# A change to a kernel

A Trainium2 kernel in raw Bass. Each change is traced through the code before it is run; then its result is given, and at the end why.

## The inputs

The reference program's inputs, by name, type and shape:

~~~text
L0_attn_a_x: float32 [4, 512, 256]
L0_attn_a_w_qkv: float32 [256, 768]
L0_attn_a_w_out: float32 [256, 256]
L0_attn_a_ln_scale: float32 [16]
L0_attn_a_ln_bias: float32 [16]
L0_attn_b_Wq: float32 [256, 256]
L0_attn_b_Wk: float32 [256, 256]
L0_attn_b_Wv: float32 [256, 256]
L0_attn_b_Wo: float32 [256, 256]
L0_ffn_router_w: float32 [32, 256]
L0_ffn_expert_bias: float32 [32]
L0_ffn_gate_w: float32 [32, 128, 256]
L0_ffn_up_w: float32 [32, 128, 256]
L0_ffn_down_w: float32 [32, 256, 128]
L0_ffn_shared_gate_w: float32 [128, 256]
L0_ffn_shared_up_w: float32 [128, 256]
L0_ffn_shared_down_w: float32 [256, 128]
~~~

## The kernel

This version passes the check below. Parts that the changes do not touch are left out, as marked.

~~~python
from contextlib import ExitStack
import numpy as np
import concourse.bass as bass
from concourse import mybir
F32 = mybir.dt.float32
BF16 = mybir.dt.bfloat16
I32 = mybir.dt.int32
U32 = mybir.dt.uint32
ALU = mybir.AluOpType
ACT = mybir.ActivationFunctionType
AX = mybir.AxisListType
P = 128
D = 256
NB, T = 4, 512
TJ = T // P
NT = NB * TJ
H, HD = 16, 16
HG = H // 4
QK = 2 * H * HD
EPS = 1e-5
E, I, K = 32, 128, 4
CLIP = 7.0
MASKED = -3.0e38
PARTS = 6
KS = PARTS * HD
Q_PARTS = {"h": (0, 2, 5), "m": (1, 3), "l": (4,)}
K_PARTS = {"h": (0, 1, 4), "m": (2, 3), "l": (5,)}
UNITS = [(0, 0, 0, 256, True), (0, 1, 128, 128, True),
         (1, 0, 0, 256, False), (1, 1, 0, 256, False), (1, 2, 0, 256, True), (1, 3, 128, 128, True)]
NU = len(UNITS)
SLOT = P
REG = T * NB + P
ROW = D + 2 * K
MT = NT * K + E
FAR = float(1 << 17)
NRES = NT * P * K
C_ID, C_KEEP, C_COS, C_SIN, C_IOTA, C_RES, C_LT, C_MASK, C_MASKT = range(9)
C_COLS = [P, P, TJ * HD, TJ * HD, E + 16 + 1 + 1, NT * K, P, P, P]
C_AT = [sum(C_COLS[:i]) for i in range(len(C_COLS) + 1)]
C_KEPT = C_AT[C_LT]
# ... lines 41 to 62 left out
def wait(eng, sem, n):
    if not isinstance(n, int) or n > 0:
        eng.wait_ge(sem, n)
class Count:
    def __init__(self, sem, base=0, per=None):
        self.sem, self.base, self.per, self.n = sem, base, per, 0
    def next(self):
        self.n += 1
        return self.base + self.n
    def close(self):
        assert self.per is None or self.n == self.per, (self.n, self.per)
def inverse_root(v, y, t, x, done):
    v.reciprocal(y[:, :], y[:, :]).then_inc(done, 1)
    v.wait_ge(done, 1)
    v.tensor_tensor(t[:, :], y[:, :], y[:, :], ALU.mult).then_inc(done, 1)
    v.wait_ge(done, 2)
    v.tensor_tensor(t[:, :], t[:, :], x, ALU.mult).then_inc(done, 1)
    v.wait_ge(done, 3)
    v.tensor_scalar(t[:, :], t[:, :], -0.5, 1.5, ALU.mult, ALU.add).then_inc(done, 1)
    v.wait_ge(done, 4)
    v.tensor_tensor(y[:, :], y[:, :], t[:, :], ALU.mult).then_inc(done, 1)
def attention(nc, sb, rotary, w_qkv, w_out, ln):
    X, ps, const = sb["X"], sb["ps"], sb["const"]
# ... lines 86 to 90 left out
    KR = KS if rotary else KS + 3
    tag = "a" if rotary else "b"
    sems = []
    with ExitStack() as ctx:
        def buf(name, shape, dt=F32):
            return ctx.enter_context(nc.sbuf_tensor(f"{name}_{tag}_sb", shape, dt))
        def sem(name):
            sems.append(nc.alloc_semaphore(f"{name}_{tag}"))
            return sems[-1]
# ... lines 100 to 158 left out
        NUB = HG * NU
        NMB = TJ * H // 2
        NQ = 2 * HG
        SLOTS = NUB
        BEHIND = 3 if rotary else 2
        GAP = 3 if rotary else 4
        AT_NORM, AT_TURN, AT_X, AT_VALUES, AT_PROJECT, AT_READ = (0, 1, 2, 3, 3, 4) if rotary else range(6)
        if rotary:
            AT_ADD, AT_CENTRE, AT_SQUARE, AT_VAR, AT_STD, AT_DIVIDE, AT_SCALE, AT_HIGH, AT_REST, AT_MID, AT_LOW = (
                range(5, 16))
        else:
            AT_HIGH, AT_REST, AT_MID, AT_LOW = range(6, 10)
        LATE = max(0, GAP * (TJ - 1) + AT_LOW + 1 - SLOTS)
        def stage(t, at):
            j, off = divmod(t - at, GAP)
            return [j] if off == 0 and 0 <= j < TJ else []
        def parts(t, which, s):
            return t[:, which, :, s * HD:(s + 1) * HD]
        def evac_stack(act, b, j):
            act.wait_ge(stQ_psum, TJ * b + j + 1)
            act.activation(st[0:KS, 0, :, j * P:(j + 1) * P],
                           stackT[0:KS, 0:2, :].rearrange("p g (h n) -> p (g h) n", n=P), ACT.Copy).then_inc(stA_ready, 1)
        def evac_out(act, b, c):
            last = NU * (c // 2) + (2 if c % 2 == 0 else NU)
            act.wait_ge(pv_done, NUB * b + last)
            if c >= 2:
                act.wait_ge(o_psum, NQ * b + c - 1)
            act.activation(oT[:, c % 2, :], oacc, ACT.Copy).then_inc(oT_ready, 1)
# ... lines 187 to 199 left out
        def turn_out(pe, b, c):
            pe.wait_ge(oT_ready, NQ * b + c + 1)
            if c >= 1:
                pe.wait_ge(o_read, NQ * b + c)
            elif not rotary:
                pe.wait_ge(nmT_ready, b + 1)
            for i in range(2):
                mm = pe.transpose(misc[:, i * P:(i + 1) * P],
                                  oT[:, c % 2, i * P:(i + 1) * P], ident)
            mm.then_inc(o_psum, 1)
        def rotate(v, b, j):
            v.wait_ge(qkv_psum, TJ * b + j + 1)
            src = p_qk.rearrange("p (h s d) -> p h s d", s=2, d=HD // 2)
            dst = tmp[:, j % 2, :].rearrange("p (h s d) -> p h s d", s=2, d=HD // 2)
            s8 = sin[:, j, :].rearrange("p (s d) -> p s d", s=2)
            for s in range(2):
                v.tensor_tensor(dst[:, :, s, :], src[:, :, 1 - s, :], s8[:, s:s + 1, :].broadcast_to((P, 2 * H, HD // 2)),
                                ALU.mult)
            v.tensor_tensor(qk[:, j, :].rearrange("p (h d) -> p h d", d=HD), p_qk.rearrange("p (h d) -> p h d", d=HD),
                            cos[:, j:j + 1, :].broadcast_to((P, 2 * H, HD)), ALU.mult).then_inc(rot_parts, 1)
        def normalise(v, b, c, own):
            v.wait_ge(o_psum, NQ * b + c + 1)
            o = misc.rearrange("p (i h d) -> p i h d", i=2, d=32)
            wait(v, o_read, NQ * b + c)
            r = rec[:, :].rearrange("p (i h o) -> p i h o", i=2, o=1)
            v.reciprocal(r, o[:, :, :, HD:HD + 1]).then_inc(dve_done, 1)
            v.wait_ge(dve_done, own.next())
            g, qc = c // 2, c % 2
            zz = z[:, 2 * qc:2 * qc + 2, 4 * HD * g:4 * HD * (g + 1)].rearrange("p i (h d) -> p i h d", d=HD)
            v.tensor_tensor(zz, o[:, :, :, 0:HD], r.broadcast_to((P, 2, 4, HD)), ALU.mult).then_inc(o_read, 1)
        block = ctx.enter_context(nc.Block())
        @block.sync
        def _(sp):
            sp.dma_start(wqkv[:, :, :], w_qkv.rearrange("(c p) n -> p c n", p=P)).then_inc(w_in, 16)
            sp.dma_start(wout[:, :, :], w_out.rearrange("(c p) n -> p c n", p=P)).then_inc(w_in, 16)
            sp.dma_start(lnv[:, :, :], ln).then_inc(w_in, 16)
            if not rotary:
                def batch(b):
                    sp.wait_ge(nmT_ready, b + 1)
                    sp.dma_start(sb["max_d"], nmT[:, :]).then_inc(max_out, 16)
                    sp.wait_ge(max_out, 16 * b + 16)
                    sp.dma_start(st[KS:KR, 0, :, :], sb["max_d"].rearrange("(a h) t -> a h t", a=3)).then_inc(max_rows, 16)
                batch(0)
                with sp.Fori(1, NB) as b:
                    batch(b)
                sp.wait_ge(max_rows, 16 * NB)
        @block.gpsimd
        def _(pool):
            pool.memset(Vs[:, :, :, HD:HD + 1], 1.0).then_inc(v_ones, 1)
            pool.memset(Vs[:, :, :, HD + 1:32], 0.0).then_inc(v_ones, 1)
            if not rotary:
                pool.memset(nms[:, :, :, :], 0.0).then_inc(v_ones, 1)
                pool.wait_ge(v_ones, 3)
                pool.memset(st[KS:KR, 1, :, :], 1.0).then_inc(v_ones, 1)
            pool.wait_ge(v_ones, 2 if rotary else 4)
            pool.wait_ge(w_in, 48)
            PER = TJ if rotary else 0
            def add_rotated(b, j):
                pool.wait_ge(rot_parts, TJ * b + j + 1)
                pool.tensor_tensor(qk[:, j, :], qk[:, j, :], tmp[:, j % 2, :], ALU.add).then_inc(rotated, 1)
            def subtract_high(b, j):
                v = qk[:, j, :].rearrange("p (w h d) -> p w h d", w=2, d=HD)
                pool.wait_ge(hi_ready, TJ * b + j + 1)
                pool.tensor_tensor(v, v, stk[:, j, :, :, 0:HD], ALU.subtract).then_inc(rest_ready, 1)
            def subtract_middle(b, j):
                v = qk[:, j, :].rearrange("p (w h d) -> p w h d", w=2, d=HD)
                pool.wait_ge(rest_ready, TJ * b + j + 1)
                pool.wait_ge(mid_ready, TJ * b + j + 1)
                for w, at in ((0, Q_PARTS), (1, K_PARTS)):
                    pool.tensor_tensor(parts(stk[:, j], w, at["l"][0]), v[:, w], parts(stk[:, j], w, at["m"][0]),
                                       ALU.subtract).then_inc(lo_ready, 1)
            def scale_and_bias(b, j, own):
                pool.wait_ge(scaled, TJ * b + j + 1)
                v = qk[:, j, :].rearrange("p (h d) -> p h d", d=HD)
                pool.tensor_tensor(v, v, lnv[:, 0:1, :].broadcast_to((P, 2 * H, HD)), ALU.mult).then_inc(pool_done, 1)
                pool.wait_ge(pool_done, own.next())
                pool.tensor_tensor(v, v, lnv[:, 1:2, :].broadcast_to((P, 2 * H, HD)), ALU.add).then_inc(normed, 1)
            def prepare(b, t, own):
                if rotary:
                    for j in stage(t, AT_ADD):
                        add_rotated(b, j)
                    for j in stage(t, AT_SCALE):
                        scale_and_bias(b, j, own)
                for j in stage(t, AT_REST):
                    subtract_high(b, j)
                for j in stage(t, AT_LOW):
                    subtract_middle(b, j)
# ... lines 287 to 310 left out
        def _(act):
            act.wait_ge(stats_ready, 1)
            act.activation(rstd[:, :], mv[:, :, 1], ACT.Sqrt).then_inc(std0_ready, 1)
            def transposed_x(b, j):
                act.wait_ge(xT_psum, TJ * b + j + 1)
                wait(act, qkv_psum, TJ * b + j)
                act.activation(xT[:, :], p_xT.rearrange("p (c n) -> p c n", c=2), ACT.Copy).then_inc(xT_ready, 1)
            def values(b, j):
                act.wait_ge(v_psum, TJ * b + j + 1)
                if j == 0:
                    wait(act, vs_ready, b)
                act.activation(v_next[:, j, :], p_v, ACT.Copy).then_inc(v_ready, 1)
            def move_values(b):
                wait(act, pv_done, NUB * b)
                act.wait_ge(v_ready, TJ * b + TJ)
                act.activation(Vs[:, :, :, 0:HD], v_next[:, :, :].rearrange("p j (h d) -> p j h d", d=HD), ACT.Copy
                               ).then_inc(vs_ready, 1)
            def high(b, j):
                act.wait_ge(normed if rotary else qk_read, TJ * b + j + 1)
                wait(act, stK_psum, TJ * (b - 1) + j + 1)
                v = qk[:, j, :].rearrange("p (w h d) -> p w h d", w=2, d=HD)
                act.activation(stk[:, j, :, :, 0:HD], v, ACT.Copy).then_inc(hi_ready, 1)
            def middle(b, j):
                v = qk[:, j, :].rearrange("p (w h d) -> p w h d", w=2, d=HD)
                act.wait_ge(rest_ready, TJ * b + j + 1)
                act.activation(parts(stk[:, j], 0, Q_PARTS["m"][0]), v[:, 0], ACT.Copy)
                act.activation(parts(stk[:, j], 1, K_PARTS["m"][0]), v[:, 1], ACT.Copy).then_inc(mid_ready, 1)
# ... lines 338 to 399 left out
        def _(pe):
# ... lines 401 to 403 left out
            def turn_x(b, j):
                pe.wait_ge(xn_ready, TJ * b + j + 1)
                wait(pe, v_ready, TJ * b + j)
                if j == 0:
                    wait(pe, zT_ready, TJ * (b - 1))
                for c in range(2):
                    mm = pe.transpose(p_xT[:, c * P:(c + 1) * P], xn[:, c * P:(c + 1) * P], ident)
                mm.then_inc(xT_psum, 1)
            def project_v(b, j):
                pe.wait_ge(xT_ready, TJ * b + j + 1)
                for c in range(2):
                    mm = pe.matmul(p_v, xT[:, c, :], wqkv[:, c, QK:], start=(c == 0), stop=(c == 1))
                mm.then_inc(v_psum, 1)
            def project_qk(b, j):
                wait(pe, rot_parts if rotary else qk_read, TJ * b + j)
                for c in range(2):
                    mm = pe.matmul(p_qk, xT[:, c, :], wqkv[:, c, 0:QK], start=(c == 0), stop=(c == 1))
                mm.then_inc(qkv_psum, 1)
            def prepare(b, t):
                for j in stage(t, AT_TURN):
                    turn_x(b, j)
                for j in stage(t, AT_VALUES):
                    project_v(b, j)
                for j in stage(t, AT_PROJECT):
                    project_qk(b, j)
            def transpose_stack(b, j):
                pe.wait_ge(stack_ready, TJ * b + j + 1)
                pe.wait_ge(lo_ready, 2 * (TJ * b + j + 1))
                if j == 0:
                    wait(pe, s_read if rotary else p_ready, NUB * b)
                for w, evacuated, done in ((0, stA_ready, stQ_psum), (1, stD_ready, stK_psum)):
                    wait(pe, evacuated, TJ * b + j)
                    for h in range(H):
                        mm = pe.transpose(stackT[0:KS, 2 * w + h // 8, (h % 8) * P:(h % 8 + 1) * P],
                                          stk[:, j, w, h, :], ident_bf[:, :])
                    mm.then_inc(done, 1)
            def turn(b, more):
# ... lines 441 to 468 left out
                for g in range(HG):
                    for n, (qc, mt, off, w, diag) in enumerate(UNITS):
                        u += 1
                        if u > 2:
                            pe.wait_ge(s_read if rotary else p_ready, NUB * b + u - 2)
                        for i in range(4):
                            h = 4 * g + i
# ... lines 476 to 490 left out
                for j in range(TJ):
# ... lines 492 to 494 left out
                    elif more:
                        pe.wait_ge(v_ready, TJ * b + 2 * TJ)
                        pe.wait_ge(rot_parts if rotary else qk_read, TJ * b + 2 * TJ)
                    for c in range(2):
                        mm = pe.transpose(p_zT[j % 2][:, c * P:(c + 1) * P], z[:, j, c * P:(c + 1) * P], ident)
# ... lines 500 to 517 left out
        def _(v):
# ... lines 519 to 528 left out
            PER = NQ + (0 if rotary else 3)
            PREP = 6 * TJ if rotary else 0
            def standardise(b, j):
                wait(v, xT_psum, TJ * b + j)
                x = X[:, bass.ds(TJ * b + j, 1), :].rearrange("p o d -> p (o d)")
                v.tensor_scalar(xn[:, :], x, mv[:, bass.ds(TJ * b + j, 1), 0:1].rearrange("p o d -> p (o d)"),
                                rstd[:, bass.ds(TJ * b + j, 1)], ALU.subtract, ALU.mult).then_inc(xn_ready, 1)
            def copy_qk(b, j):
                v.wait_ge(qkv_psum, TJ * b + j + 1)
                v.tensor_scalar(qk[:, j, 0:D], p_qk[:, 0:D], HD ** -0.5, None, ALU.mult)
                v.tensor_copy(qk[:, j, D:QK], p_qk[:, D:QK]).then_inc(qk_read, 1)
            def centre(b, j, own):
                hv = qk[:, j, :].rearrange("p (h d) -> p h d", d=HD)
                v.wait_ge(rotated, TJ * b + j + 1)
                v.tensor_reduce(msum[:, j, :], hv, AX.X, ALU.add).then_inc(prep_done, 1)
                v.wait_ge(prep_done, own.next())
                m = msum[:, j, :].rearrange("p (h o) -> p h o", o=1).broadcast_to((P, 2 * H, HD))
                v.scalar_tensor_tensor(out=hv, in0=m, scalar=-1.0 / HD, in1=hv, op0=ALU.mult, op1=ALU.add
                                       ).then_inc(centred, 1)
            def variance(b, j, own):
                v.wait_ge(squared, TJ * b + j + 1)
                v.wait_ge(centred, TJ * b + j + 1)
                v.tensor_reduce(msum[:, j, :], tmp[:, j % 2, :].rearrange("p (h d) -> p h d", d=HD),
                                AX.X, ALU.add).then_inc(prep_done, 1)
                v.wait_ge(prep_done, own.next())
                v.tensor_scalar(msum[:, j, :], msum[:, j, :], 1.0 / HD, EPS, ALU.mult, ALU.add).then_inc(var_ready, 1)
            def divide(b, j, own):
                def then(ins):
                    ins.then_inc(prep_done, 1)
                    v.wait_ge(prep_done, own.next())
# ... lines 559 to 567 left out
            def repeat_parts(b, j):
                v.wait_ge(hi_ready, TJ * b + j + 1)
                v.wait_ge(mid_ready, TJ * b + j + 1)
                for w, at in ((0, Q_PARTS), (1, K_PARTS)):
                    for p in "hm":
                        for s in at[p][1:]:
                            last = v.tensor_copy(parts(stk[:, j], w, s), parts(stk[:, j], w, at[p][0]))
                last.then_inc(stack_ready, 1)
            def keys_stack(b, j):
                v.wait_ge(stK_psum, TJ * b + j + 1)
                v.tensor_copy(st[0:KS, 1, :, j * P:(j + 1) * P],
                              stackT[0:KS, 2:4, :].rearrange("p g (h n) -> p (g h) n", n=P)).then_inc(stD_ready, 1)
            def prepare(b, t, own):
                for j in stage(t, AT_NORM):
                    standardise(b, j)
                for j in stage(t, AT_READ):
                    if rotary:
                        rotate(v, b, j)
                    else:
                        copy_qk(b, j)
                if rotary:
# ... lines 589 to 596 left out
            def turn(b, more):
                own = Count(dve_done, b * PER, PER)
                ahead = Count(prep_done, (b + 1) * PREP, PREP)
                if not rotary:
                    n = 0
                    for j in range(TJ):
# ... lines 603 to 638 left out
                for j in range(TJ):
                    if more:
                        keys_stack(b + 1, j)
                    v.wait_ge(y_psum, TJ * b + j + 1)
                    x = X[:, bass.ds(TJ * b + j, 1), :].rearrange("p o d -> p (o d)")
                    v.tensor_tensor(x, x, p_o[j % 2], ALU.add).then_inc(x_added, 1)
                own.close()
            first = Count(prep_done, 0, PREP)
            for t in range(SLOTS + LATE):
                prepare(0, t, first)
            for j in range(TJ):
                keys_stack(0, j)
            turn(0, True)
            with v.Fori(1, NB - 1) as b:
                turn(b, True)
            turn(NB - 1, False)
    return sems
def experts(nc, sb, xs_d, y_d, down_d, tag):
    X, ps, const, Wgu = sb["X"], sb["ps"], sb["const"], sb["Wgu"]
    before_bf, ones_bf = sb["before_bf"], sb["ones_bf"]
    ident = const[:, C_AT[C_ID]:C_AT[C_ID] + P]
    io = C_AT[C_IOTA]
    iota_e, steps, iota_p = const[:, io:io + E], const[:, io + E:io + E + 16], const[:, io + E + 16:io + E + 17]
    res_c = const[:, C_AT[C_RES]:C_KEPT].rearrange("p (t k) -> p t k", k=K)
    RING, BACK = 8, 4
    CLS = bass.IndirectOffsetOnAxis
    sems = []
    with ExitStack() as ctx:
        def buf(name, shape, dt=F32):
            return ctx.enter_context(nc.sbuf_tensor(f"{name}_{tag}_sb", shape, dt))
        def sem(name):
            sems.append(nc.alloc_semaphore(f"{name}_{tag}"))
            return sems[-1]
        Wd = buf("Wd", [P, E + 1, D])
        stats, mv, rstd = buf("stats", [P, NT, 6]), buf("mv", [P, NT, 2]), buf("rstd", [P, NT])
        rt = buf("rt", [P, NT])
        pad, padp = buf("pad", [P, 1]), buf("padp", [P, 1])
        rows = buf("rows", [P, NT, ROW])
        xT_all = buf("xT_all", [P, 2, NT, P])
        s_gu, s_sg = buf("s_gu", [P, 2, T]), buf("s_sg", [P, T])
        xT = buf("xT", [P, 2, 2, P])
        gu, sg, h, hT = buf("gu", [P, 4, 2 * I]), buf("sg", [P, 4, I]), buf("h", [P, 2, I]), buf("hT", [P, 2, P])
        mag, ex, lg1, sp = (buf(n, [P, NT * E]) for n in ("mag", "ex", "lg1", "sp"))
        score, biased = buf("score", [P, NT, E]), buf("biased", [P, TJ, E])
        top = buf("top", [P, TJ, 8])
        topi = buf("topi", [P, TJ, 8], U32)
        topf = buf("topf", [P, TJ, K])
        hot, prod = buf("hot", [P, TJ, K, E]), buf("prod", [P, TJ, K, E])
        mask = buf("mask", [P, TJ, E], BF16)
        place, place0 = buf("place", [P, TJ, E]), buf("place0", [P, E])
        count, base = buf("count", [P, E]), buf("base", [P, E])
        picked, total, posf = buf("picked", [P, TJ, K]), buf("total", [P, TJ]), buf("posf", [P, TJ, K])
        posi = buf("posi", [P, NT, K], I32)
        weight = buf("weight", [P, NT, K])
        dummy = buf("dummy", [P, ROW])
        many = buf("many", [P, E, 16])
        tiles_e, ends, starts, one_e = (buf(n, [P, E]) for n in ("tiles_e", "ends", "starts", "one_e"))
        hot_e = buf("hot_e", [P, E])
        meta = buf("meta", [P, 8])
        diag, ones = buf("diag", [P, P]), buf("ones", [P, P])
        tile_e = buf("tile_e", [P, P])
        plan = buf("plan", [1, 2, P], I32)
        tails = buf("tails", [1, E], I32)
        xs = buf("xs", [P, RING, ROW])
        ys = rows[:, :, :].rearrange("p t r -> p (t r)")[:, 0:RING * D].rearrange("p (q d) -> p q d", q=RING)
        toi = buf("toi", [P, RING], I32)
        tof = buf("tof", [P, RING])
        to4 = buf("to4", [P, RING, K])
        yk = xT_all[:, :, :, :].rearrange("p c t n -> p (c t n)").rearrange("p (q k d) -> p q k d", q=BACK, k=K)
        router = buf("router", [P, 2, E])
        bias = buf("bias", [P, E])
        p_logit = ps[:, 0, :]
        p_rank = ps[:, 1, 0:TJ * E]
        p_total = ps[:, 1, TJ * E:(TJ + 1) * E]
        p_gu = [ps[:, 2 + k, 0:2 * I] for k in range(2)]
        p_y = [ps[:, 4 + k, 0:D] for k in range(2)]
        p_xT = [ps[:, 6 + k, 0:D] for k in range(2)]
        p_hT = [ps[:, k, 0:P] for k in range(2)]
        p_sgu = [ps[:, 2 + k, :] for k in range(2)]
        w_in, wd_in, set_up = sem("w_in"), sem("wd_in"), sem("set_up")
        dve_done, stats_ready, rstd_ready, xn_ready = sem("dve_done"), sem("stats_ready"), sem("rstd_ready"), sem("xn_ready")
        bn_done, soft_part = sem("bn_done"), sem("soft_part")
        xT_psum, xT_ready, gu_psum, clipped = sem("xT_psum"), sem("xT_ready"), sem("gu_psum"), sem("clipped")
        sig_ready, h_ready, hT_psum, hT_ready = sem("sig_ready"), sem("h_ready"), sem("hT_psum"), sem("hT_ready")
        y_psum, x_added = sem("y_psum"), sem("x_added")
        logit_psum, mag_ready, ex_ready, plus1, ln_ready = (
            sem("logit_psum"), sem("mag_ready"), sem("ex_ready"), sem("plus1"), sem("ln_ready"))
        soft_ready, score_ready, mask_ready, rank_psum, pos_ready = (
            sem("soft_ready"), sem("score_ready"), sem("mask_ready"), sem("rank_psum"), sem("pos_ready"))
        sent = sem("sent")
        dummy_ready, meta_ready, plan_psum, plan_ready, tails_in = (
            sem("dummy_ready"), sem("meta_ready"), sem("plan_psum"), sem("plan_ready"), sem("tails_in"))
        loaded = [sem(f"loaded{k}") for k in range(RING)]
        stored = [sem(f"stored{k}") for k in range(RING)]
        t_xT_psum, t_xT, t_gu_psum, t_clip = sem("t_xT_psum"), sem("t_xT"), sem("t_gu_psum"), sem("t_clip")
        t_sig, t_h, t_hT_psum, t_hT = sem("t_sig"), sem("t_h"), sem("t_hT_psum"), sem("t_hT")
        t_y_psum, t_y, t_to, t_acc = sem("t_y_psum"), sem("t_y"), sem("t_to"), sem("t_acc")
        back = [sem(f"back{k}") for k in range(BACK)]
        summed = sem("summed")
        def turns(eng, step, n_lag):
            for g in range(2):
                for u in range(RING):
                    step(eng, g, u)
            with eng.Fori(2, MT // RING) as g:
                for u in range(RING):
                    step(eng, g, u)
            for u in range(n_lag):
                step(eng, MT // RING, u)
        def at(g, u, lag):
            i = RING * g + (u - lag)
            if isinstance(g, int) and not 0 <= i < MT:
                return None
            return i, (u - lag) % RING, g + (u - lag) // RING
        L_UP, L_SIG, L_H, L_TH, L_DOWN = 1, 2, 2, 3, 4
        def sp_step(sp, g, u):
            i, q, turn = at(g, u, 0)
            row = sp.value_load(plan[0:1, 1, bass.ds(i, 1)], min_val=0, max_val=E * REG)
            if not isinstance(g, int) or g >= 1:
                sp.wait_ge(t_xT_psum, i - RING + 1)
                sp.wait_ge(t_acc, i - RING + 1)
            sp.dma_start(xs[:, q, :], xs_d[bass.ds(row, P), :]).then_inc(loaded[q], 16)
        expert = {}
        def expert_of(pe, i, k):
            if k not in expert:
                expert[k] = pe.value_load(plan[0:1, 0, bass.ds(i, 1)], min_val=0, max_val=E - 1)
            return expert[k]
        def pe_step(pe, g, u):
# ... lines 766 to 768 left out
            if a:
                i, q, turn = a
                pe.wait_ge(loaded[q], 16 * (turn + 1))
                if not isinstance(i, int) or i >= 2:
                    pe.wait_ge(t_xT, i - 1)
                for c in range(2):
# ... lines 775 to 777 left out
            if a:
                i, q, turn = a
                e = expert_of(pe, i, u - L_UP)
                pe.wait_ge(t_xT, i + 1)
                if not isinstance(i, int) or i >= 2:
                    pe.wait_ge(t_clip, i - 1)
                for c in range(2):
                    mm = pe.matmul(p_gu[q % 2], xT[:, q % 2, c, :],
                                   Wgu[:, c, bass.ds(e, 1), :].rearrange("p o n -> p (o n)"), start=(c == 0), stop=(c == 1))
                mm.then_inc(t_gu_psum, 1)
            a = at(g, u, L_TH)
            if a:
                i, q, turn = a
                pe.wait_ge(t_h, i + 1)
                if not isinstance(i, int) or i >= 2:
                    pe.wait_ge(t_hT, i - 1)
                pe.transpose(p_hT[q % 2], h[:, q % 2, :], ident).then_inc(t_hT_psum, 1)
            a = at(g, u, L_DOWN)
            if a:
                i, q, turn = a
                e = expert_of(pe, i, u - L_DOWN)
                pe.wait_ge(t_hT, i + 1)
                if not isinstance(i, int) or i >= 2:
                    pe.wait_ge(t_y, i - 1)
                pe.matmul(p_y[q % 2], hT[:, q % 2, :], Wd[:, bass.ds(e, 1), :].rearrange("p o n -> p (o n)"),
                          start=True, stop=True).then_inc(t_y_psum, 1)
        def act_step(act, g, u):
            a = at(g, u, 0)
            if a:
                i, q, turn = a
                act.wait_ge(t_xT_psum, i + 1)
                if not isinstance(i, int) or i >= 2:
                    act.wait_ge(t_gu_psum, i - 1)
                act.activation(xT[:, q % 2], p_xT[q % 2].rearrange("p (c n) -> p c n", c=2), ACT.Copy).then_inc(t_xT, 1)
            a = at(g, u, L_SIG)
            if a:
                i, q, turn = a
                act.wait_ge(t_clip, i + 1)
                if not isinstance(i, int) or i >= 4:
                    act.wait_ge(t_h, i - 3)
                act.activation(sg[:, q % 4, :], gu[:, q % 4, 0:I], ACT.Sigmoid).then_inc(t_sig, 1)
            a = at(g, u, L_TH)
            if a:
                i, q, turn = a
                act.wait_ge(t_hT_psum, i + 1)
                if not isinstance(i, int) or i >= 2:
                    act.wait_ge(t_y_psum, i - 1)
                act.activation(hT[:, q % 2, :], p_hT[q % 2], ACT.Copy).then_inc(t_hT, 1)
        def dve_step(v, g, u):
            a = at(g, u, L_UP)
            if a:
                i, q, turn = a
                v.wait_ge(t_gu_psum, i + 1)
                if not isinstance(i, int) or i >= 4:
                    v.wait_ge(t_h, i - 3)
                v.tensor_scalar(gu[:, q % 4, :], p_gu[q % 2], CLIP, -CLIP, ALU.min, ALU.max).then_inc(t_clip, 1)
                v.wait_ge(loaded[q], 16 * (turn + 1))
                v.scalar_tensor_tensor(out=to4[:, q, :], in0=xs[:, q, D:D + K], scalar=tile_e[:, bass.ds(i, 1)],
                                       in1=xs[:, q, D + K:ROW], op0=ALU.is_equal, op1=ALU.mult,
                                       accum_out=tof[:, q:q + 1]).then_inc(t_acc, 1)
# ... lines 838 to 843 left out
            if a:
                i, q, turn = a
                v.wait_ge(t_acc, i + 1)
                if not isinstance(i, int) or i >= RING:
                    v.wait_ge(stored[q], 16 * turn)
                v.tensor_scalar(toi[:, q:q + 1], tof[:, q:q + 1], FAR, None, ALU.add).then_inc(t_to, 1)
            a = at(g, u, L_H)
            if a:
                i, q, turn = a
                v.wait_ge(t_gs, i + 1)
                if not isinstance(i, int) or i >= 2:
                    v.wait_ge(t_hT_psum, i - 1)
                v.tensor_tensor(h[:, q % 2, :], sg[:, q % 4, :], gu[:, q % 4, I:], ALU.mult).then_inc(t_h, 1)
            a = at(g, u, L_DOWN)
            if a:
                i, q, turn = a
                v.wait_ge(t_y_psum, i + 1)
                if not isinstance(i, int) or i >= RING:
                    v.wait_ge(stored[q], 16 * turn)
                v.tensor_copy(ys[:, q, :], p_y[q % 2]).then_inc(t_y, 1)
        def absorb(pool, n):
            wait(pool, absorbed, n)
            pool.tensor_tensor(padp[:, :], base[:, 0:1], base[:, 0:1], ALU.add).then_inc(absorbed, 1)
        def pool_step(pool, g, u):
            a = at(g, u, L_DOWN)
            if a:
                i, q, turn = a
                pool.wait_ge(t_to, i + 1)
                pool.wait_ge(t_y, i + 1)
                absorb(pool, i)
                pool.indirect_dma_start(y_d, CLS(ap=toi[:, q:q + 1], axis=0), ys[:, q, :], None,
                                        bounds_check=NRES - 1, oob_is_err=False).then_inc(stored[q], 16)
        def logits(pe, n):
            pe.wait_ge(xT_ready, n + 1)
            for c in range(2):
                mm = pe.matmul(p_logit[:, n * E:(n + 1) * E], xT_all[:, c, n, :], router[:, c, :],
                               start=(c == 0), stop=(c == 1))
            if n == NT - 1:
                mm.then_inc(logit_psum, 1)
        std_ready = sem("std_ready")
        absorbed, t_gs, h_half, planned, part_sum = sem("absorbed"), sem("t_gs"), sem("h_half"), sem("planned"), sem("part_sum")
        block = ctx.enter_context(nc.Block())
        @block.sync
        def _(sp):
            sp.dma_start(router[:, :, :], sb["router_d"].rearrange("(c p) n -> p c n", p=P)).then_inc(w_in, 16)
            sp.dma_start(bias[:, :], sb["bias_d"]).then_inc(w_in, 16)
            sp.dma_start(Wd[:, :, :], down_d).then_inc(wd_in, 16)
            sp.wait_ge(dummy_ready, 4)
            sp.dma_start(xs_d[E * REG:E * REG + P, :], dummy[:, :]).then_inc(tails_in, 16)
            sp.wait_ge(plan_ready, 3)
            with sp.Fori(0, E) as e:
                row = sp.value_load(tails[0:1, bass.ds(e, 1)], min_val=0, max_val=E * REG)
                sp.dma_start(xs_d[bass.ds(row, P), :], dummy[:, :]).then_inc(tails_in, 16)
            sp.wait_ge(tails_in, 16 * (E + 1))
            sp.wait_ge(sent, 16 * NT * K)
            turns(sp, sp_step, 0)
            for q in range(RING):
                sp.wait_ge(stored[q], 16 * MT // RING)
            y_v = y_d.rearrange("(t p k) d -> p t (k d)", p=P, k=K)
            def four_tiles(g):
                for q in range(BACK):
                    if not isinstance(g, int):
                        sp.wait_ge(summed, BACK * (g - 1) + q + 1)
                    sp.dma_start(yk[:, q], y_v[:, bass.ds(BACK * g + q, 1), :]).then_inc(back[q], 16)
            four_tiles(0)
            with sp.Fori(1, NT // BACK) as g:
                four_tiles(g)
        @block.gpsimd
        def _(pool):
            pool.memset(ones[:, :], 1.0).then_inc(set_up, 1)
            pool.memset(one_e[:, :], 1.0).then_inc(set_up, 1)
            pool.memset(count[:, :], 0.0).then_inc(set_up, 1)
            pool.memset(dummy[:, 0:D], 0.0).then_inc(dummy_ready, 1)
            pool.memset(dummy[:, D:D + K], -1.0).then_inc(dummy_ready, 1)
            pool.memset(dummy[:, D + K:ROW], 0.0).then_inc(dummy_ready, 1)
            pool.tensor_scalar(base[:, :], iota_e, float(REG), None, ALU.mult).then_inc(dummy_ready, 1)
            pool.wait_ge(set_up, 3)
            pool.wait_ge(dummy_ready, 4)
            for b in range(NB):
                pool.wait_ge(pos_ready, b + 1)
                for j in range(TJ):
                    for k in range(K):
                        pool.indirect_dma_start(xs_d, CLS(ap=posi[:, TJ * b + j, k:k + 1], axis=0),
                                                rows[:, TJ * b + j, :], None).then_inc(sent, 16)
            turns(pool, pool_step, L_DOWN)
            for q in range(RING):
                pool.wait_ge(stored[q], 16 * MT // RING)
        @block.scalar
        def _(act):
            act.wait_ge(stats_ready, 1)
            act.activation(rstd[:, :], mv[:, :, 1], ACT.Sqrt).then_inc(std_ready, 1)
            for n in range(NT):
                act.wait_ge(xT_psum, n + 1)
                act.activation(xT_all[:, :, n, :], p_xT[n % 2].rearrange("p (c n) -> p c n", c=2), ACT.Copy
                               ).then_inc(xT_ready, 1)
            act.wait_ge(logit_psum, 1)
            act.activation(mag[:, :], p_logit, ACT.Abs).then_inc(mag_ready, 1)
            act.wait_ge(mag_ready, 1)
            act.activation(ex[:, :], mag[:, :], ACT.Exp, scale=-1.0).then_inc(ex_ready, 1)
            act.wait_ge(plus1, 1)
            act.activation(lg1[:, :], sp[:, :], ACT.Ln).then_inc(ln_ready, 1)
            act.wait_ge(soft_ready, 1)
            act.activation(score[:, :, :].rearrange("p t e -> p (t e)"), sp[:, :], ACT.Sqrt).then_inc(score_ready, 1)
            def batch(b):
                act.wait_ge(clipped, b + 1)
                wait(act, h_ready, b)
                act.activation(s_sg[:, :], s_gu[:, 0, :], ACT.Sigmoid).then_inc(sig_ready, 1)
            batch(0)
            with act.Fori(1, NB) as b:
                batch(b)
            turns(act, act_step, L_DOWN)
        @block.tensor
        def _(pe):
            pe.wait_ge(w_in, 32)
            for n in range(NT):
                pe.wait_ge(xn_ready, n + 1)
                if n >= 2:
                    pe.wait_ge(xT_ready, n - 1)
                for c in range(2):
                    mm = pe.transpose(p_xT[n % 2][:, c * P:(c + 1) * P], rows[:, n, c * P:(c + 1) * P], ident)
                mm.then_inc(xT_psum, 1)
                if n >= 1:
                    logits(pe, n - 1)
            logits(pe, NT - 1)
            for b in range(NB):
                pe.wait_ge(mask_ready, b + 1)
                pe.matmul(p_rank, before_bf[:, :], mask[:, :, :].rearrange("p t e -> p (t e)"),
                          start=True, stop=False, skip_group_check=True)
                for j in range(TJ - 1):
                    pe.matmul(p_rank[:, (j + 1) * E:].rearrange("p (t e) -> p t e", e=E), ones_bf[:, :],
                              mask[:, j:j + 1, :].broadcast_to((P, TJ - 1 - j, E)), start=False, stop=False,
                              skip_group_check=True)
                for j in range(TJ):
                    mm = pe.matmul(p_total, ones_bf[:, :], mask[:, j, :], start=False, stop=(j == TJ - 1),
                                   skip_group_check=True)
                mm.then_inc(rank_psum, 1)
            pe.wait_ge(meta_ready, 1)
            pe.matmul(ps[0:1, 0, 0:P], meta[:, 6:7], ident, start=True, stop=True)
            pe.matmul(ps[0:1, 0, P:2 * P], meta[:, 5:6], ident, start=True, stop=True)
            pe.matmul(ps[:, 1, 0:P], ones[:, :], diag[:, :], start=True, stop=True).then_inc(plan_psum, 1)
            pe.wait_ge(sb["wgu_in"], 16)
            pe.wait_ge(wd_in, 16)
            def batch(b):
                wait(pe, clipped, b)
                for k in range(2):
                    for c in range(2):
                        mm = pe.matmul(p_sgu[k], Wgu[:, c, E, k * I:(k + 1) * I],
                                       xT_all[:, c, bass.ds(TJ * b, TJ), :].rearrange("p t n -> p (t n)"),
                                       start=(c == 0), stop=(c == 1))
                mm.then_inc(gu_psum, 1)
                pe.wait_ge(h_ready, b + 1)
                for j in range(TJ):
                    if j >= 2:
                        pe.wait_ge(x_added, TJ * b + j - 1)
                    else:
                        wait(pe, x_added, TJ * b)
                    pe.matmul(p_y[j % 2], s_gu[:, 0, j * P:(j + 1) * P], Wd[:, E, :], start=True, stop=True
                              ).then_inc(y_psum, 1)
            batch(0)
            with pe.Fori(1, NB) as b:
                batch(b)
            pe.wait_ge(plan_ready, 3)
            turns(pe, pe_step, L_DOWN)
        @block.vector
        def _(v):
# ... lines 1009 to 1036 left out
            PER = 18
            def batch(b):
                own = Count(dve_done, b * PER, PER)
                def then(ins):
                    ins.then_inc(dve_done, 1)
                    v.wait_ge(dve_done, own.next())
                sc = [score[:, bass.ds(TJ * b + j, 1), :] for j in range(TJ)]
                b4 = bias[:, :].rearrange("p (o e) -> p o e", o=1).broadcast_to((P, TJ, E))
                then(v.tensor_tensor(biased[:, :, :], score[:, bass.ds(TJ * b, TJ), :], b4, ALU.add))
                v.memset(pad[:, :], 0.0)
                for j in range(TJ):
# ... lines 1048 to 1058 left out
                then(last)
                with nc.allow_low_precision(reason="zeros and ones, exact in bf16"):
                    v.tensor_reduce(mask[:, :, :], hot[:, :, :, :].rearrange("p t k e -> p t e k"), AX.X, ALU.add
                                    ).then_inc(mask_ready, 1)
# ... lines 1063 to 1068 left out
                then(v.reciprocal(total[:, :], total[:, :]))
                then(v.tensor_tensor(weight[:, bass.ds(TJ * b, TJ), :], picked[:, :, :],
                                     total[:, :].rearrange("p (t o) -> p t o", o=1).broadcast_to((P, TJ, K)), ALU.mult))
                v.wait_ge(rank_psum, b + 1)
# ... lines 1073 to 1079 left out
                then(v.tensor_reduce(posf[:, :, :], prod[:, :, :, :], AX.X, ALU.add))
                then(v.tensor_copy(rows[:, bass.ds(TJ * b, TJ), D:D + K], topf[:, :, :]))
                then(v.tensor_copy(rows[:, bass.ds(TJ * b, TJ), D + K:ROW], res_c[:, bass.ds(TJ * b, TJ), :]))
                v.tensor_copy(posi[:, bass.ds(TJ * b, TJ), :], posf[:, :, :]).then_inc(pos_ready, 1)
                own.close()
            with v.Fori(0, NB) as b:
                batch(b)
            chain = Count(planned)
            def then(ins):
                ins.then_inc(planned, 1)
                v.wait_ge(planned, chain.next())
# ... lines 1091 to 1113 left out
            v.tensor_copy(tails[:, :], place0[0:1, :]).then_inc(plan_ready, 1)
            v.wait_ge(plan_psum, 1)
            v.tensor_copy(tile_e[:, :], ps[:, 1, 0:P]).then_inc(plan_ready, 1)
            v.tensor_copy(plan[:, :, :].rearrange("o a n -> o (a n)"), ps[0:1, 0, 0:2 * P]).then_inc(plan_ready, 1)
            v.wait_ge(plan_ready, 3)
            def shared(b):
                v.wait_ge(gu_psum, b + 1)
                wait(v, y_psum, TJ * b)
                for k in range(2):
                    ins = v.tensor_scalar(s_gu[:, k, :], p_sgu[k], CLIP, -CLIP, ALU.min, ALU.max)
                ins.then_inc(clipped, 1)
                v.wait_ge(sig_ready, b + 1)
                v.tensor_tensor(s_gu[:, 0, :], s_sg[:, :], s_gu[:, 0, :], ALU.mult).then_inc(h_half, 1)
                v.wait_ge(h_half, b + 1)
                v.tensor_tensor(s_gu[:, 0, :], s_gu[:, 0, :], s_gu[:, 1, :], ALU.mult).then_inc(h_ready, 1)
                for j in range(TJ):
                    v.wait_ge(y_psum, TJ * b + j + 1)
                    x = X[:, bass.ds(TJ * b + j, 1), :].rearrange("p o d -> p (o d)")
                    v.tensor_tensor(x, x, p_y[j % 2], ALU.add).then_inc(x_added, 1)
            shared(0)
            with v.Fori(1, NB) as b:
                shared(b)
            turns(v, dve_step, L_DOWN)
            with v.Fori(0, NT // BACK) as g:
                for k in range(K):
                    for q in range(BACK):
                        n = BACK * g + q
                        x = X[:, bass.ds(n, 1), :].rearrange("p o d -> p (o d)")
                        w = weight[:, bass.ds(n, 1), k:k + 1].rearrange("p o k -> p (o k)")
                        if k == 0:
                            v.wait_ge(back[q], 16 * (g + 1))
                        else:
                            v.wait_ge(part_sum, (K - 1) * BACK * g + BACK * (k - 1) + q + 1)
                        v.scalar_tensor_tensor(out=x, in0=yk[:, q, k, :], scalar=w, in1=x, op0=ALU.mult, op1=ALU.add
                                               ).then_inc(summed if k == K - 1 else part_sum, 1)
            v.wait_ge(summed, NT)
    return sems
def load_constants(nc, sb, x, const_d, gate_up):
    with (nc.semaphore("c_in") as c_in, nc.semaphore("c_cast") as c_cast, nc.semaphore("c_ones") as c_ones,
          nc.sbuf_tensor("masks_sb", [P, C_AT[-1] - C_KEPT], F32) as masks, nc.Block() as block):
        @block.sync
        def _(sp):
            sp.dma_start(sb["const"][:, :], const_d[:, 0:C_KEPT]).then_inc(c_in, 16)
            sp.dma_start(masks[:, :], const_d[:, C_KEPT:]).then_inc(c_in, 16)
            sp.dma_start(sb["X"][:, :, :], x.rearrange("(t p) d -> p t d", p=P)).then_inc(c_in, 16)
            sp.dma_start(sb["Wgu"][:, :, :, :], gate_up.rearrange("(c p) e n -> p c e n", p=P)).then_inc(sb["wgu_in"], 16)
            sp.wait_ge(c_in, 48)
        @block.gpsimd
        def _(pool):
            pool.memset(sb["ones_bf"][:, :], 1.0).then_inc(c_ones, 1)
            pool.wait_ge(c_ones, 1)
        @block.scalar
        def _(act):
            act.wait_ge(c_in, 48)
            act.activation(sb["ident_bf"][:, :], sb["const"][:, C_AT[C_ID]:C_AT[C_ID] + P], ACT.Copy).then_inc(c_cast, 1)
            for name, at in (("mask_bf", C_MASK), ("maskT_bf", C_MASKT), ("before_bf", C_LT)):
                act.activation(sb[name][:, :], masks[:, C_AT[at] - C_KEPT:C_AT[at] - C_KEPT + P], ACT.Copy
                               ).then_inc(c_cast, 1)
            act.wait_ge(c_cast, 4)
def store(nc, sb, out):
    with nc.semaphore("stored") as stored, nc.Block() as block:
        @block.sync
        def _(sp):
            sp.dma_start(out.rearrange("(t p) d -> p t d", p=P), sb["X"][:, :, :]).then_inc(stored, 16)
            sp.wait_ge(stored, 16)
def program(nc, x, const_d, wqkv_a, wout_a, ln_a, wqkv_b, wout_b, router, bias, gate_up, down, out, what="afbf"):
    with ExitStack() as ctx:
        def buf(name, shape, dt=F32):
            return ctx.enter_context(nc.sbuf_tensor(name + "_sb", shape, dt))
        sb = {"X": buf("X", [P, NT, D]), "const": buf("const", [P, C_KEPT]),
              "ps": ctx.enter_context(nc.psum_tensor("ps", [P, 8, 512], F32))}
# ... lines 1185 to 1187 left out
        sb["wgu_in"] = ctx.enter_context(nc.semaphore("wgu_in"))
        sb["router_d"], sb["bias_d"] = router, bias
        xs_d = nc.dram_tensor("dispatched", (E * REG + P, ROW), F32, kind="Internal").ap()
        y_d = nc.dram_tensor("results", (NRES, D), F32, kind="Internal").ap()
        sb["max_d"] = nc.dram_tensor("maxima", (3 * H, T), BF16, kind="Internal").ap()
        load_constants(nc, sb, x, const_d, gate_up)
        for n, w in enumerate(what):
            if w == "f":
                used = experts(nc, sb, xs_d, y_d, down, str(n))
            else:
                used = attention(nc, sb, w == "a", *((wqkv_a, wout_a) if w == "a" else (wqkv_b, wout_b)), ln_a)
            nc.clear_and_free_semaphores(used)
            nc.all_engine_barrier()
        store(nc, sb, out)
def layout(L0_attn_a_x, L0_attn_a_w_qkv, L0_attn_a_w_out, L0_attn_a_ln_scale, L0_attn_a_ln_bias, L0_attn_b_Wq,
           L0_attn_b_Wk, L0_attn_b_Wv, L0_attn_b_Wo, L0_ffn_router_w, L0_ffn_expert_bias, L0_ffn_gate_w, L0_ffn_up_w,
           L0_ffn_down_w, L0_ffn_shared_gate_w, L0_ffn_shared_up_w, L0_ffn_shared_down_w):
    def rows(*vectors):
        return np.ascontiguousarray(np.broadcast_to(np.stack(vectors)[None], (P, len(vectors), vectors[0].shape[0])))
    t = np.ascontiguousarray
    return {
# ... lines 1209 to 1211 left out
        "wout_a": L0_attn_a_w_out,
        "ln_a": rows(L0_attn_a_ln_scale, L0_attn_a_ln_bias),
        "wqkv_b": t(np.concatenate([L0_attn_b_Wq.T, L0_attn_b_Wk.T, L0_attn_b_Wv.T], axis=1)),
        "wout_b": t(L0_attn_b_Wo.T),
# ... lines 1216 to 1222 left out
def kernel(**inputs):
    import concourse.bacc as bacc
    from concourse.bass_utils import run_bass_kernel_spmd
    arrays = layout(**{name: np.asarray(a) for name, a in inputs.items()})
    nc = bacc.Bacc("TRN2", target_bir_lowering=False, num_devices=1)
    aps = [nc.dram_tensor(n, a.shape, mybir.dt.from_np(a.dtype), kind="ExternalInput").ap() for n, a in arrays.items()]
    out = nc.dram_tensor("out", (NT * P, D), F32, kind="ExternalOutput").ap()
    program(nc, *aps, out)
    r = run_bass_kernel_spmd(nc, [arrays], core_ids=[0])
    return r.results[0]["out"].reshape(NB, T, D)
~~~

## The check

Each version is built for the chip and then run in the instruction-level simulator with its race detector on. The run must end, and the outputs must be finite and agree with the reference within bounds. A version can fail by a data race, a semaphore race, a deadlock, NaN or inf, wrong values, a read of memory that it has not written, or a refusal by the build. The simulator fills memory that was never written with NaN and refuses most reads of bytes that still belong to an earlier tile.

## Change 1, to the kernel above

~~~diff
--- before.py
+++ after.py
@@ -660,7 +660,7 @@
     io = C_AT[C_IOTA]
     iota_e, steps, iota_p = const[:, io:io + E], const[:, io + E:io + E + 16], const[:, io + E + 16:io + E + 17]
     res_c = const[:, C_AT[C_RES]:C_KEPT].rearrange("p (t k) -> p t k", k=K)
-    RING, BACK = 8, 4
+    RING, BACK = 8, 8
     CLS = bass.IndirectOffsetOnAxis
     sems = []
     with ExitStack() as ctx:
@@ -704,7 +704,9 @@
         toi = buf("toi", [P, RING], I32)
         tof = buf("tof", [P, RING])
         to4 = buf("to4", [P, RING, K])
-        yk = xT_all[:, :, :, :].rearrange("p c t n -> p (c t n)").rearrange("p (q k d) -> p q k d", q=BACK, k=K)
+        halves = [xT_all[:, :, :, :].rearrange("p c t n -> p (c t n)"),
+                  rows[:, :, :].rearrange("p t r -> p (t r)")[:, 0:BACK // 2 * K * D]]
+        yk = [halves[q * 2 // BACK].rearrange("p (q k d) -> p q k d", k=K, d=D)[:, q % (BACK // 2)] for q in range(BACK)]
         router = buf("router", [P, 2, E])
         bias = buf("bias", [P, E])
         p_logit = ps[:, 0, :]
@@ -900,14 +902,14 @@
             for q in range(RING):
                 sp.wait_ge(stored[q], 16 * MT // RING)
             y_v = y_d.rearrange("(t p k) d -> p t (k d)", p=P, k=K)
-            def four_tiles(g):
+            def tiles_back(g):
                 for q in range(BACK):
                     if not isinstance(g, int):
                         sp.wait_ge(summed, BACK * (g - 1) + q + 1)
-                    sp.dma_start(yk[:, q], y_v[:, bass.ds(BACK * g + q, 1), :]).then_inc(back[q], 16)
-            four_tiles(0)
+                    sp.dma_start(yk[q].rearrange("p (o k) d -> p o (k d)", o=1), y_v[:, bass.ds(BACK * g + q, 1), :]).then_inc(back[q], 16)
+            tiles_back(0)
             with sp.Fori(1, NT // BACK) as g:
-                four_tiles(g)
+                tiles_back(g)
         @block.gpsimd
         def _(pool):
             pool.memset(ones[:, :], 1.0).then_inc(set_up, 1)
@@ -1135,17 +1137,20 @@
                 shared(b)
             turns(v, dve_step, L_DOWN)
             with v.Fori(0, NT // BACK) as g:
-                for k in range(K):
-                    for q in range(BACK):
-                        n = BACK * g + q
-                        x = X[:, bass.ds(n, 1), :].rearrange("p o d -> p (o d)")
-                        w = weight[:, bass.ds(n, 1), k:k + 1].rearrange("p o k -> p (o k)")
-                        if k == 0:
-                            v.wait_ge(back[q], 16 * (g + 1))
-                        else:
-                            v.wait_ge(part_sum, (K - 1) * BACK * g + BACK * (k - 1) + q + 1)
-                        v.scalar_tensor_tensor(out=x, in0=yk[:, q, k, :], scalar=w, in1=x, op0=ALU.mult, op1=ALU.add
-                                               ).then_inc(summed if k == K - 1 else part_sum, 1)
+                for pair in range(BACK // 2):
+                    before = (K - 1) * (BACK * g + 2 * pair)
+                    for k in range(K):
+                        for i in range(2):
+                            q = 2 * pair + i
+                            n = BACK * g + q
+                            x = X[:, bass.ds(n, 1), :].rearrange("p o d -> p (o d)")
+                            w = weight[:, bass.ds(n, 1), k:k + 1].rearrange("p o k -> p (o k)")
+                            if k == 0:
+                                v.wait_ge(back[q], 16 * (g + 1))
+                            else:
+                                v.wait_ge(part_sum, before + 2 * (k - 1) + i + 1)
+                            v.scalar_tensor_tensor(out=x, in0=yk[q][:, k, :], scalar=w, in1=x, op0=ALU.mult, op1=ALU.add
+                                                   ).then_inc(summed if k == K - 1 else part_sum, 1)
             v.wait_ge(summed, NT)
     return sems
 def load_constants(nc, sb, x, const_d, gate_up):
~~~

### Trace

1. The hunks in order:
   - `RING, BACK = 8, 8` doubles the read-back slots. It lengthens the list `back` to 8 semaphores and sets `NT // BACK` to 2.
   - `yk` becomes a list of 8 views: four on `xT_all`, four on `rows`.
   - `four_tiles` becomes `tiles_back`. Each DMA destination is now `yk[q]` reshaped to `p o (k d)`, and the `summed` wait formula uses the new `BACK`.
   - The final Vector loop is reordered to pair, k, i, with a new `part_sum` threshold based on `before`.

2. View sizes.
   - `xT_all` is [128, 2, 16, 128], which is 4096 floats per partition. One slot is K·D = 1024 floats, so four slots fill it exactly.
   - `ROW` = 256 + 8 = 264, so `rows` is 16·264 = 4224 floats. The slice `0:BACK // 2 * K * D` is 0:4096, which lies inside it.
   - `halves[q * 2 // BACK]` gives 0 for q = 0..3 and 1 for q = 4..7, and `q % (BACK // 2)` gives 0..3 in each half. The eight slots are therefore disjoint.
   - No buffer grows.

3. Operand forms.
   - `yk[q]` is [128, 4, 256] with steps 256 and 1. The reshape to [128, 1, 1024] splits off a size-1 dim and merges contiguous dims. `y_v[:, ds, :]` is [128, 1, 1024], so the two sides agree.
   - Partition stays dim 0 on the SBUF side, as the Trainium skill's SBUF page requires, and no later dim steps across partitions.
   - The Vector operand `yk[q][:, k, :]` is [128, 256]. It starts at partition 0, as `x` does, so the two SBUF inputs share a quadrant.

4. Does the slice of `rows` still have readers or writers when `tiles_back(0)` writes it? Its printed uses before the ring, in turn:
   - The PE transposes read `rows` for `xT_psum`. Scalar waits on that before `xT_ready`, the logits follow, and so routing and the sends come after.
   - Vector writes columns D:ROW in `batch`. Each of those copies goes through `then`, which waits, before the `pos_ready` increment. Pool waits on `pos_ready` before it sends.
   - The indirect sends read whole rows. Sync runs `sp.wait_ge(sent, 16 * NT * K)`, which is 1024. There are 16·4 = 64 sends at 16 each, so this wait needs every one of them.

   All of these finish before the ring starts.

5. `ys` also lies in `rows`, at floats 0:2048, so slots q = 4 and 5 overlay it.
   - Its writer is `v.tensor_copy(ys[:, q, :], p_y[q % 2]).then_inc(t_y, 1)`. Its reader is Pool's indirect DMA, which waits `t_y` and increments `stored[q]`.
   - Before `tiles_back(0)`, Sync waits `stored[q]` at `16 * MT // RING` for all eight q.
   - MT = 64 + 32 = 96, giving 192, and 12 stores per q at 16 each total 192.
   - Each full count means the DMA has read its source and landed its data. The same waits also put the `y_d` writes before the reads. The overlay closes on those eight waits.

6. `xT_all` has its last readers in PE's shared matmuls, with `gu_psum` on the last one of each batch. Vector waits `gu_psum` up to 4 in `shared` before it enters `turns`. Its `t_y` there leads to Pool's stores and then to Sync's `stored` waits. So slots 0..3 are free as well.

7. `back` counts.
   - `back[q]` receives 16 per g, so it reaches 16 and then 32. Vector waits `16 * (g + 1)`, the full count each time.
   - Could the second DMA on one `back[q]` mix with the first? It is issued after `summed >= q + 1`. Vector reaches that increment only after its wait of 16 on `back[q]`. Only one DMA per semaphore is in flight, so the warning on the DMA page about shared semaphores does not apply.

8. `summed` order.
   - Sync at g = 1 waits `8 * 0 + q + 1`, so it assumes that the (q+1)-th increment belongs to tile q.
   - New Vector order: pair 0 reaches k = 3 with i = 0 and then i = 1, giving 1 and 2 for q = 0 and 1. Pair 1 gives 3 and 4, pair 2 gives 5 and 6, and pair 3 gives 7 and 8. At g = 1 the values run from 9 to 16.
   - The assumption holds. The last `v.wait_ge(summed, NT)` asks for 16 and receives 16.
   - Is slot q free at that moment? The k = 3 add for q waited on the k = 2 add, which waited on k = 1, which waited on k = 0. All four reads of the slot are therefore complete.

9. `part_sum` thresholds. Each tile contributes 3, and each pair contributes 6.
   - g = 0, pair 0: `before` = 0. k = 0 increments to 1 and 2. k = 1 waits 1 and 2, then increments to 3 and 4. k = 2 waits 3 and 4, then increments to 5 and 6. k = 3 waits 5 and 6.
   - g = 0, pair 2: `before` = 3·4 = 12. Pairs 0 and 1 have given 12, so the waits are 13 to 18.
   - g = 1, pair 3: `before` = 3·(8 + 6) = 42. Before it stand 24 + 18 = 42 increments. The last waits are 47 and 48, and the total is 48.
   - Each wait names the add of the same tile one k earlier. The read-after-write on `x` is thus held by a semaphore, which the Vector page asks for because its DRAIN is no data fence. The neighbour between them works on the other tile.

10. Deadlock? The first eight loads wait on no `summed`. Vector at pair 0 needs only `back[0]` and `back[1]`. At g = 1, Sync's wait for q = 0 needs `summed` 1, which Vector gives inside g = 0 without any second load. Sync proceeds in q order and Vector consumes in that same order, so no cycle forms.

11. Loop and index forms.
    - `sp.Fori(1, 2)` makes one trip, with loads of tiles 8 to 15. `v.Fori(0, 2)` covers n = 0..15.
    - The wait inside `tiles_back` is guarded by `not isinstance(g, int)`, and the loop variable is a runtime value like those of the other `Fori` loops.
    - `before` multiplies an int by a sum on the loop variable. `2 * (TJ * b + j + 1)` is the same form under a runtime b.

12. Semaphores and values. The printed list in `experts` has about 78 names with four more `back`. All of them are appended to `sems` and cleared afterwards. Each tile adds its four results in k order to the same `x` with the same weight, so the sums do not change. Parts of `batch` and `dve_step` are left out; the printed lines show every use of `back`, `summed` and `part_sum` that matters here.

13. Weighing. No fault was found. The riskiest new access is the read-back DMA into `rows` over `ys` and the sent rows. It is closed by `sp.wait_ge(sent, 16 * NT * K)` and the eight `sp.wait_ge(stored[q], 16 * MT // RING)` lines. The reordered `part_sum` and `summed` counts match at the first, middle and last trips. The forecast is that the version passes.

Verdict before the run: it passes the check (chance of passing: 92 in 100).

### Result

The version failed with a data race.

~~~text
RaceCondition: Single-core race (core 0)
WRITE(xT_all_1_sb) without proper synchronization with prior op WRITE(xT_all_1_sb) that updates back0_1 to 16, but this WRITE only waited on back0_1 >= 0. Both are SDMA packets (numbered per (queue, engine) ring, over the whole run, in the order their producers registered them): prior is packets on HWDGE queue of SP (qSPDynamicHW) engines 0,1,2,3,4,5,6,7,8,9,10,11,12,13,14,15 (#139 on engine 0); current is packets on HWDGE queue of SP (qSPDynamicHW) engines 0,1,2,3,4,5,6,7,8,9,10,11,12,13,14,15 (#147 on engine 0): same ring (engine 0), but no packet from #139 up to (not including) #147 carries [cut]
Prior Instruction I-4237 :  SP DMACopy wait:S[stored7_1]>=192 out=[dt.float32@xT_all_1_sb_set:[[4096, 128], [1, 1024]]] in=[dt.float32@results_set:[[1024, 128], [1, 1024]]] queue=qSPDynamicHW mode=Copy oob_is_err=True cce_op=AluOpType.bypass single_packet=False ant_dge_precooked=True  update:S[back0_1]+=16
Current Instruction I-4250 :  SP DMACopy out=[dt.float32@xT_all_1_sb_set:[[4096, 128], [1, 1024]]] in=[dt.float32@results_set+1048576:[[1024, 128], [1, 1024]]] queue=qSPDynamicHW mode=Copy oob_is_err=True cce_op=AluOpType.bypass single_packet=False ant_dge_precooked=True  update:S[back0_1]+=16
~~~

## Trying a fix

Both instructions write slot 0: I-4237 in `tiles_back(0)`, I-4250 in the `sp.Fori(1, NT // BACK)` trip. `wait:S[stored7_1]>=192` belongs to the prior; the current prints no wait. Its fixed offset 1048576 is 8 tiles of 128 * 1024 floats, so g is likely the plain int 1. `BACK = 8` leaves that loop one trip instead of three. `if not isinstance(g, int)` then drops `summed`, and Sync reissues while `back0_1` is only known to be at least 0. The message is cut after "carries". The repair tests the threshold: `wait` skips q - 7 <= 0 at g = 0 and waits q + 1 at g = 1, which follows Vector's `back[q]` wait. No other printed `Fori` has one trip.

~~~diff
--- before.py
+++ after.py
@@ -905,6 +905,5 @@
             def tiles_back(g):
                 for q in range(BACK):
-                    if not isinstance(g, int):
-                        sp.wait_ge(summed, BACK * (g - 1) + q + 1)
+                    wait(sp, summed, BACK * (g - 1) + q + 1)
                     sp.dma_start(yk[q].rearrange("p (o k) d -> p o (k d)", o=1), y_v[:, bass.ds(BACK * g + q, 1), :]).then_inc(back[q], 16)
             tiles_back(0)
~~~

At g = 0 the thresholds run from -7 to 0 and nothing waits; at g = 1 they are 1 to 8, whether g is an int or a runtime value. Each `summed` count follows all reads of its slot and the first load's full 16. Vector supplies these counts from the first eight loads, so no deadlock arises. The main risk is a later fault that the early stop hid, or a wait that was missing for another reason; both seem small. Chance of passing: 91 in 100.

The patched version passed the check.

The run confirms the cure: with a runtime `g` both forms emit the same wait, so the pass bears out that the one-trip loop handed over a plain int. The patch restores the intended order and gives up no read-back slot. The guard could be mended instead as `if not isinstance(g, int) or g >= 1:`, untested. That every one-trip `Fori` does this is not shown, and the patched version was not run on a chip.

## Why change 1 failed

The deciding rule is that two writes on one ring are not ordered by their place in the queue, and nothing orders them across engines. The Trainium skill's DMA page says so, and also warns against two DMAs in flight on one semaphore. With `BACK = 4` the runtime index made the guard emit the wait. A chip could be harmed: tile 8 may replace tile 0 before Vector adds it (not run).

The trace in hindsight. Step 11 went wrong. It saw that "`sp.Fori(1, 2)` makes one trip" and still assumed that "the loop variable is a runtime value like those of the other `Fori` loops". Steps 7, 8 and 10 describe a wait that was not emitted: step 7's "It is issued after `summed >= q + 1`", step 8's slot reuse and step 10's Sync wait. Their counts are right, and hold for the patched version. Step 7's claim that only one DMA per semaphore is in flight has no support without that wait. Neither has step 12's "so the sums do not change", since a slot may hold tile q + 8 when Vector adds tile q. Step 13 then named the first read-back over `ys` as the riskiest access, while the race was between the first and second read-back into one slot.

The printed code showed the danger. The guard tests the type of `g`, not whether it is the first round, while `sp_step` writes `if not isinstance(g, int) or g >= 1:`, and the helper `wait` tests the threshold; both survive an int. The other printed `Fori` loops have more than one trip, so they offered no precedent for a one-trip loop. Testing the guard with `g` = 1 as an int would have exposed the missing wait.

To carry over. When a changed constant cuts a `Fori` to one trip, test each `isinstance(g, int)` guard in its body with the index as a plain int, and check that the reuse wait is still emitted.
